# A change to a kernel

A Trainium2 kernel in Tile. Each change is traced through the code before it is run; then its result is given, and at the end why.

## The inputs

From the reference program:

~~~python
kernel_name = 'mk_xattn_ffn_d1_seqx_r4_3b9cda'
~~~

The reference program's inputs, by name, type and shape:

~~~text
x: float32 [8, 256, 512]
ctx_2048: float32 [8, 256, 512]
mask_Bx1x2048_fk1: float32 [8, 1, 512]
L0_xattn_Wq: float32 [256, 256]
L0_xattn_bq: float32 [256]
L0_xattn_Wk: float32 [256, 256]
L0_xattn_bk: float32 [256]
L0_xattn_Wv: float32 [256, 256]
L0_xattn_bv: float32 [256]
L0_ffn_router_w: float32 [8, 512]
L0_ffn_shared_gate: float32 [352, 512]
L0_ffn_shared_up: float32 [352, 512]
L0_ffn_shared_down: float32 [512, 352]
L0_ffn_w_gate: float32 [8, 352, 512]
L0_ffn_w_up: float32 [8, 352, 512]
L0_ffn_w_down: float32 [8, 512, 352]
~~~

## The kernel

This version passes the check below. Parts that the changes do not touch are left out, as marked.

~~~python
from collections import deque
from contextlib import ExitStack
import concourse.bass as bass
import concourse.tile as tile
from concourse import mybir
from concourse.masks import make_identity, make_upper_triangular
from concourse._compat import with_exitstack
F32 = mybir.dt.float32
BF16 = mybir.dt.bfloat16
I32 = mybir.dt.int32
AF = mybir.ActivationFunctionType
ALU = mybir.AluOpType
AX = mybir.AxisListType
PSUM = bass.MemoryType.PSUM
P = 128
B, C, T = 8, 256, 512
HEADS, HD = 16, 16
E, I = 8, 352
NKC = T // P
ICH = [(0, 128), (128, 128), (256, 96)]
ECH = [(0, 128), (128, 128), (I - 128, 128)]
BIG = 1.0e6
EPS = 1e-5
NG = 4
NSTEP = 4
NB = B - 1
ROWS = 2 * NB * P
NT = 2 * 2 * NB + E - 1
# ... lines 29 to 46 left out
    w_up: bass.AP,
    w_down: bass.AP,
    out: bass.AP,
):
    nc = tc.nc
    ctx.enter_context(tc.manual_schedule())
    def pool(name, bufs, **kw):
        return ctx.enter_context(tc.tile_pool(name=name, bufs=bufs, **kw))
    const = pool("const", 1)
    wts = pool("wts", 1)
    one = pool("one", 1)
# ... lines 58 to 68 stand in the diff
        if turn[0]:
            nc.vector.tensor_copy(dst, ps)
        else:
            nc.scalar.copy(dst, ps)
    S = {}
    def load_batch(b, queues=None):
        q1, q2 = queues or (nc.sync, nc.sync)
        xt = two.tile([P, 2, T], F32, tag="x", name=f"x{b}")
        q1.dma_start(out=xt, in_=x[b].rearrange("(h p) t -> p h t", p=P))
        mb = one.tile([P, T], F32, tag="mb", name=f"mb{b}")
        q2.dma_start(out=mb, in_=mask[b, 0].partition_broadcast(P))
        ct = one.tile([P, 2, T], F32, tag="ctx", name=f"ctx{b}")
# ... lines 81 to 87 stand in the diff
    load_batch(0, (nc.sync, nc.scalar))
    wk_nat, wv_nat = load_square(Wk), load_square(Wv)
    ident = const.tile([P, P], F32, name="ident")
# ... lines 91 to 97 stand in the diff
        for a in range(2):
            row = NG * side + 2 * a
            nc.scalar.dma_start(out=bnat[row : row + 2, :, a, :], in_=by_group[a])
    alpha = const.tile([P, 2, 2, NG // 2], F32, name="alpha")
    beta = const.tile([P, 2, 2], F32, name="beta")
    mine = const.tile([P, 2], F32, name="mine")
    pt = ps_m.tile([P, 2, 2, NG // 2], F32, tag="mm", name="pt")
    nc.tensor.transpose(
        pt.rearrange("p s a c -> p (s a c)"), bnat.rearrange("r j a d -> r (j a d)"), ident[: 2 * NG, : 2 * NG]
    )
    nc.vector.tensor_scalar(alpha[:, 0], pt[:, 0], 0.25, None, ALU.mult)
    nc.vector.tensor_copy(alpha[:, 1], pt[:, 1])
    for a in range(2):
        r = HD * (1 - a)
        R0, R1, R2 = (rowis[:, r + i : r + i + 1] for i in range(3))
        nc.vector.tensor_reduce(mine[:, a : a + 1], rowis[:, HD * a : HD * a + HD], AX.X, ALU.add)
        nc.vector.tensor_scalar(beta[:, 0, a : a + 1], R0, -BIG, None, ALU.mult)
        nc.vector.tensor_add(beta[:, 1, a : a + 1], R0, R1)
        for R, big in ((R1, -BIG), (R0, BIG)):
            nc.vector.scalar_tensor_tensor(
                alpha[:, 0, a], R.to_broadcast([P, 2]), big, alpha[:, 0, a], ALU.mult, ALU.add
# ... lines 119 to 128 left out
    before = const.tile([P, P], BF16, name="before")
    make_upper_triangular(nc, before, 1.0, diag=False)
# ... lines 131 to 133 left out
    upto = const.tile([P, E, E], F32, name="upto")
    nc.gpsimd.memset(upto, 0.0)
    for e in range(E):
        nc.gpsimd.memset(base0[:, e : e + 1], float(ROWS * e))
        nc.gpsimd.memset(upto[:, e, : e + 1], 1.0)
    tv = const.tile([P, NT], F32, name="tv")
    nc.gpsimd.iota(tv, [[1, NT]], channel_multiplier=0, allow_small_or_imprecise_dtypes=True)
    HIT = const.tile([P, NB, 2, 2, E], F32, name="HIT")
    POS = const.tile([P, NB, 2, 2], F32, name="POS")
    WT = const.tile([P, NB, 2, 2], F32, name="WT")
    HZ = []
    for i in range(2):
        HZ.append(const.tile([P, I], BF16, name=f"hz{i}"))
    bvb = const.tile([P, C], F32, name="bvb")
    NM = []
    for i in range(2):
        nm = const.tile([P, NSTEP, P], F32, name=f"nm{i}")
        nc.gpsimd.memset(nm, 0.0)
        NM.append(nm)
    xs = dram.tile([E * ROWS, T], BF16, name="xs")
    gu16 = dram.tile([E, 2, I, T], BF16, name="gu16")
    d16 = dram.tile([E, T, I], BF16, name="d16")
    ys = dram.tile([NT * P, T], F32, name="ys")
    ACC = [[dram.tile([P, T], F32, name=f"accd{b}_{tt}") for tt in range(2)] for b in range(NB)]
    WqT = wts.tile([P, 2, 2, 4, 2, HD], F32, name="WqT")
    WkT = wts.tile([P, 2, 2, 4, 2, HD], F32, name="WkT")
    WvT = wts.tile([P, 2, C], F32, name="WvT")
    def turn_square(nat):
        pt = ps_m.tile([P, 2, 2, P], F32, tag="mm", name="pt")
        for kc in range(2):
            for oh in range(2):
                nc.tensor.transpose(pt[:, kc, oh, :], nat[:, oh, kc * P : (kc + 1) * P], ident)
        return pt.rearrange("p k o c -> p k (o c)")
    guT = wts.tile([P, E, 2, NKC, I], BF16, name="guT")
    dT = wts.tile([P, E, 3, T], BF16, name="dT")
# ... lines 169 to 175 stand in the diff
            nc.tensor.transpose(pt[:, kc, :], nat[:, kc * P : (kc + 1) * P], ident[:E, :E])
        nc.vector.tensor_copy(sguT[:, 1, :, I:], pt)
# ... lines 178 to 184 stand in the diff
                for kc in range(NKC):
                    nc.tensor.transpose(pt[:, kc, :n], nat[:n, kc * P : (kc + 1) * P], ident[:n, :n])
# ... lines 187 to 193 stand in the diff
                for ic, (i0, n) in enumerate(ICH):
                    nc.tensor.transpose(pt[:n, ic, :], nat[:, i0 : i0 + n], ident)
                cols = slice(hc * P, (hc + 1) * P)
                evacuate(dst[:, 0:2, cols], pt[:, 0:2, :])
                evacuate(dst[: ICH[2][1], 2, cols], pt[: ICH[2][1], 2, :])
            return go
        def of(gate, up, down, gu, d):
            for m, W in ((0, gate), (1, up)):
                for ic in range(3):
                    yield lambda W=W, m=m, ic=ic: up_rows(W, gu[:, m], ic)
            for hc in range(NKC):
                yield lambda hc=hc: down_rows(down, d, hc)
        todo = list(of(shared_gate, shared_up, shared_down, sguT, sdT))
        ahead = deque()
        def one_more():
            while todo and len(ahead) < 3:
                ahead.append(todo.pop(0)())
            ahead.popleft()()
        return [(0.5, one_more)] * len(todo)
    def expert_weights():
# ... lines 214 to 217 left out
        def turned(e, i):
            if i < 2:
                nc.sync.dma_start_transpose(out=guT[:, e, i], in_=gu16[e, i])
            else:
                nc.sync.dma_start_transpose(out=dT[:, e, 0:2], in_=d16[e, :, : 2 * P])
                nc.sync.dma_start_transpose(out=dT[:, e, 2], in_=d16[e, :, I - P :])
                nc.gpsimd.memset(dT[: 3 * P - I, e, 2], 0.0)
        return [[lambda e=e, i=i, f=f: f(e, i) for e in range(E) for i in range(3)] for f in (cast, turned)]
    def norm_stats(row):
        mv = four.tile([P, 2], F32, tag="mv", name="mv")
        st = two.tile([P, 6], F32, tag="st", name="st")
        nc.vector.bn_stats(st, row)
        nc.vector.bn_aggr(mv, st)
        ve = two.tile([P, 1], F32, tag="ve", name="ve")
        nc.vector.tensor_scalar(ve, mv[:, 1:2], EPS, None, ALU.add)
        rs = four.tile([P, 1], F32, tag="rs", name="rs")
        nc.gpsimd.tensor_tensor(rs, ve, mhalf, ALU.pow)
        return mv, rs
    def mask_context(b):
        s = S[b]
        for i in range(2):
            nc.gpsimd.tensor_mul(s["ctx"][:, i, :], s["ctx"][:, i, :], s["mb"])
    def start_stats(b, i):
        s = S[b]
        s["stats", i] = norm_stats(s["x"][:, i, :])
    def start_norm(b, engine):
        s = S[b]
# ... lines 245 to 251 stand in the diff
        if only in (None, 0):
            V = two.tile([P, 4, HEADS // 2, 3, HD], F32, tag="V", name=f"V{b}")
            nc.gpsimd.memset(V[:, :, :, 1, :].rearrange("p s h d -> p (s h) d"), 1.0)
            S[b]["V"] = V
        V = S[b]["V"]
        ct = S[b]["ctx"]
        by_pair = lambda t: t.rearrange("p (h o d) -> p o h d", o=2, d=HD)
        for sc in range(4) if only is None else [only]:
            ps = ps_m.tile([P, C], F32, tag="mm", name="psv")
            for kc in range(2):
                nc.tensor.matmul(
                    ps, ct[:, kc, sc * P : (sc + 1) * P], WvT[:, kc, :], start=(kc == 0), stop=(kc == 1)
                )
            for odd in range(2):
                nc.vector.scalar_tensor_tensor(
                    V[:, sc, :, 2 * odd, :],
                    by_pair(bvb)[:, odd], mcol[:, b * 4 + sc : b * 4 + sc + 1], by_pair(ps)[:, odd],
                    ALU.mult, ALU.add,
                )
    QK = {}
    EXTRA = {}
    def extra_rows(G, side, engine):
        b, g = divmod(G, NG)
        if True:
            for a in range(2):
                t = three.tile([P, T], F32, tag="extra", name=f"extra{side}_{G + a}")
                engine.tensor_scalar(
                    t, S[b]["mb"], alpha[:, side, a, g // 2 : g // 2 + 1], beta[:, side, a : a + 1],
                    ALU.mult, ALU.add,
                )
                EXTRA[G + a, side] = t
    def project_qk(G, side):
        b, g = divmod(G, NG)
        W, rhs = ((WqT, S[b]["xm"]), (WkT, S[b]["ctx"]))[side]
        ps = ps_m.tile([P, T], F32, tag="mm", name="psk" if side else "psq")
        for kc in range(2):
            nc.tensor.matmul(
                ps, W[:, kc, g // 2].rearrange("p j a d -> p (j a d)"), rhs[:, kc, :],
                start=(kc == 0), stop=(kc == 1),
            )
        for a in range(2):
            t = four.tile([P, T], F32, tag="qk"[side], name=f"{'qk'[side]}{G + a}")
            nc.vector.scalar_tensor_tensor(
                t, ps, mine[:, a : a + 1], EXTRA.pop((G + a, side)), ALU.mult, ALU.add
            )
            QK.setdefault(G + a, []).append(t)
    def row_max(G, tci, half, tag="s1"):
        q, k = QK[G]
        ps = ps_s.tile([P, 2, T], F32, tag=tag, name=tag)
        for jj in range(2):
            r = slice(32 * (2 * half + jj), 32 * (2 * half + jj) + 32)
            nc.tensor.matmul(ps[:, jj, :], q[r, tci * P : (tci + 1) * P], k[r, :], start=True, stop=True)
        c0 = 64 * half + HD * (1 - G % 2) + 2
        nc.vector.reduce_max(NM[G % 2][:, tci, c0 : c0 + 33 : 32], ps, axis=AX.X)
    def take_max(G):
        q, _ = QK[G]
        ps = ps_m.tile([P, T], F32, tag="mm", name="psn")
        for tci in range(NSTEP):
# ... lines 310 to 312 left out
    def exp_scores(G, sc, half):
        q, k = QK[G]
        if (G, sc) not in ET:
            ET[G, sc] = {}
        ps = ps_s.tile([P, 2, T], F32, tag="s2", name="s2")
        for jj in range(2):
            r = slice(32 * (2 * half + jj), 32 * (2 * half + jj) + 32)
            nc.tensor.matmul(ps[:, jj, :], k[r, sc * P : (sc + 1) * P], q[r, :], start=True, stop=True)
        e = three.tile([P, 2, T], F32, tag="e", name="e")
        nc.scalar.activation(e, ps, AF.Exp)
        ET[G, sc][half] = e
    AVT = {}
    def attend(G, sc):
        b, g = divmod(G, NG)
        V = S[b]["V"]
        if sc == 0:
            AVT[G] = ps_av.tile([P, T], F32, tag="av", name="av")
        et = ET.pop((G, sc))
        for j in (2, 3, 0, 1):
            nc.tensor.matmul(
                AVT[G][32 * j : 32 * j + 32, :],
                V[:, sc, 2 * g + j // 2, j % 2 : j % 2 + 2, :].rearrange("p o d -> p (o d)"),
                et[j // 2][:, j % 2, :],
                start=(sc == 0),
                stop=(sc == NSTEP - 1),
            )
    UT = {}
    def divide_copy(G):
        u = one.tile([P, T], F32, tag="u", name=f"u{G}")
        nc.scalar.copy(u, AVT.pop(G))
        UT[G] = u
    OT = {}
    def divide(G):
        b, g = divmod(G, NG)
        u = UT.pop(G)
        ps = ps_m.tile([P, NSTEP, P], F32, tag="mm", name="psd")
        for tci in range(NSTEP):
            nc.tensor.transpose(ps[:, tci, :], u[:, tci * P : (tci + 1) * P], ident)
        if g % 2 == 0:
            OT[b, g // 2] = one.tile([P, NSTEP, 2, 4, HD], F32, tag="O", name=f"O{G}")
        blocks = ps.rearrange("p c (h k d) -> p (c h) k d", k=4, d=HD)
        rd = two.tile([P, 2 * NSTEP, 2, 1], F32, tag="rd16", name="rd")
        nc.vector.reciprocal(rd[:, :, :, 0], blocks[:, :, 1:3, 0])
        m = mcol[:, 4 * b : 4 * b + 4].rearrange("p (c o) -> p c o", o=1)
        by_c = rd.rearrange("p (c h) o x -> p c (h o x)", h=2)
        nc.vector.tensor_mul(by_c, by_c, m.to_broadcast([P, NSTEP, 4]))
        for o in range(2):
            nc.vector.tensor_mul(
                OT[b, g // 2][:, :, g % 2, o::2, :],
                ps.rearrange("p c (h k d) -> p c h k d", k=4, d=HD)[:, :, :, 3 * o, :],
                rd.rearrange("p (c h) o x -> p c h o x", h=2)[:, :, :, o, :].to_broadcast([P, NSTEP, 2, HD]),
            )
    def residual(b, tt):
        s = S[b]
        ps = ps_m.tile([P, T], F32, tag="mm", name="psx")
# ... lines 368 to 374 stand in the diff
        S[b]["tstats", tt] = norm_stats(S[b]["acc", tt])
    def token_norm(b, tt):
        s = S[b]
# ... lines 378 to 384 stand in the diff
    def late(tag):
        if tag not in LATE:
            LATE[tag] = one.tile([P, 4, T], BF16, tag=tag, name="late_" + tag)
        return LATE[tag]
    def turn_tokens(b, tt):
# ... lines 390 to 396 stand in the diff
        for kc in range(NKC):
            nc.tensor.transpose(ps[:, kc, :], xn[:, kc * P : (kc + 1) * P], ident)
        cols = slice(tt * P, (tt + 1) * P)
        nc.scalar.copy(s["xT"][:, :, cols], ps)
        if b >= NB:
            nc.gpsimd.tensor_copy(s["xTb"][:, :, cols], s["xT"][:, :, cols])
        else:
            s["xnb", tt] = two.tile([P, T], BF16, tag="xnb", name="xnb")
            nc.gpsimd.tensor_copy(s["xnb", tt], xn)
    def route(b):
        sm = lambda nm, n=E: one.tile([P, 2, n], F32, tag="r_" + nm, name=nm)
# ... lines 408 to 410 left out
        def logits():
            ps = ps_m.tile([P, 2, E], F32, tag="mm", name="psr")
            for tt in range(2):
                nc.tensor.transpose(ps[:, tt, :], S[b]["logT"][:, tt * P : (tt + 1) * P], ident[:E, :E])
# ... lines 415 to 421 left out
        def weights():
# ... lines 423 to 426 left out
        def pick(i):
            left = t["w"] if i == 0 else t["left"]
            best = sm("best", 1)
            t[i] = hit = HIT[:, b, i] if b < NB else sm(f"hit{i}")
# ... lines 431 to 433 left out
        def first(i):
            first, hit = sm("first", 1), t[i]
            nc.vector.reduce_max(first[:, :, 0], hit, axis=AX.X)
            nc.vector.tensor_tensor(hit, hit, wide(first), ALU.is_equal)
            if i == 0:
                t["left"] = sm("left")
                nc.vector.scalar_tensor_tensor(t["left"], hit, -2.0, t["w"], ALU.mult, ALU.add)
        def combine():
            nc.vector.tensor_add(t[0], t[0], t[1])
            comb16 = one.tile([P, 2, E], BF16, tag="r_comb16", name="comb16")
            nc.vector.tensor_mul(comb16, t["w"], t[0])
            comb = sm("comb")
            nc.vector.tensor_scalar(comb, comb16, 0.5, None, ALU.mult)
            S[b]["comb"] = comb
        def of_choice(x):
            return x.rearrange("p (o t) e -> p o t e", o=1).to_broadcast([P, 2, 2, E])
        def share():
            w16 = one.tile([P, 2, E], BF16, tag="r_comb16", name="comb16")
            nc.vector.tensor_copy(w16, t["w"])
            part = one.tile([P, 2, 2, E], F32, tag="r_part", name="part")
            nc.vector.scalar_tensor_tensor(part, HIT[:, b], 0.5, of_choice(w16), ALU.mult, ALU.mult)
            nc.vector.reduce_sum(WT[:, b], part, axis=AX.X)
            t["h16"] = h16 = one.tile([P, 2, E], BF16, tag="r_h16", name="h16")
            nc.vector.tensor_add(h16, t[0], t[1])
        def count():
            h16 = t["h16"]
            ps = ps_m.tile([P, 3, E], F32, tag="mm", name="psc")
            nc.tensor.matmul(ps[:, 0], before, h16[:, 0], start=True, stop=True)
            nc.tensor.matmul(ps[:, 1], before, h16[:, 1], start=True, stop=False)
# ... lines 463 to 467 left out
            nc.vector.tensor_tensor(
                row, ps[:, 0:2], start.rearrange("p (o e) -> p o e", o=1).to_broadcast([P, 2, E]), ALU.add
            )
            NEXT[0] = two.tile([P, E], F32, tag="r_next", name="next")
            nc.vector.tensor_add(NEXT[0], start, ps[:, 2])
        def place():
            part = one.tile([P, 2, 2, E], F32, tag="r_part", name="part")
            nc.vector.tensor_mul(part, HIT[:, b], of_choice(t["row"]))
            nc.vector.reduce_sum(POS[:, b], part, axis=AX.X)
            at = two.tile([P, 2, 2], I32, tag="r_at", name="at")
            nc.vector.tensor_copy(at, POS[:, b])
            for tt in range(2):
                for i in range(2):
                    nc.gpsimd.indirect_dma_start(
                        xs[:, :], bass.IndirectOffsetOnAxis(ap=at[:, i, tt : tt + 1], axis=0),
                        S[b]["xnb", tt][:, :], None,
                    )
        return [
            (0.15, logits), (0.0, shift), (0.0, weights), (0.0, lambda: pick(0)), (0.0, lambda: first(0)),
            (0.0, lambda: pick(1)), (0.0, lambda: first(1)),
        ] + ([(0.0, share), (0.4, count), (0.0, place)] if b < NB else [(0.0, combine)])
    NEXT = [base0]
    M = {}
    def expert_map():
        sm = lambda nm, n: one.tile([P] + n, F32, tag="m_" + nm, name=nm)
# ... lines 493 to 495 left out
        def tiles():
            n = t["n"] = sm("n", [E])
            nc.vector.tensor_sub(n, NEXT[0], base0)
            full = sm("wide", [E, 2 * NB])
            thr = row8(tv[:, : 2 * NB]).to_broadcast([P, E, 2 * NB])
            nc.vector.tensor_scalar(n, n, 1.0 / P, None, ALU.mult)
            nc.vector.tensor_tensor(full, col(n).to_broadcast([P, E, 2 * NB]), thr, ALU.is_gt)
            nc.vector.reduce_sum(n, full, axis=AX.X)
        def ends():
            part = sm("part", [E, E])
            nc.vector.tensor_mul(part, upto, row8(t["n"]).to_broadcast([P, E, E]))
            t["end"] = end = sm("end", [E])
            nc.vector.reduce_sum(end, part, axis=AX.X)
            t["shift"] = shift = sm("shift", [E])
            nc.vector.tensor_sub(shift, end, t["n"])
            nc.vector.scalar_tensor_tensor(shift, shift, float(P), base0, ALU.mult, ALU.subtract)
        def experts():
            t["past"] = past = sm("wide", [NT, E - 1])
            nc.vector.tensor_tensor(
                past, row8(t["end"][:, : E - 1]).to_broadcast([P, NT, E - 1]),
# ... lines 516 to 519 left out
            M["e"] = ei = one.tile([P, NT], I32, tag="m_ei", name="ei")
            nc.vector.tensor_copy(ei, e)
        def rows():
# ... lines 523 to 528 left out
            nc.vector.scalar_tensor_tensor(r, tv, float(P), r, ALU.mult, ALU.subtract)
            M["row"] = ri = one.tile([P, NT], I32, tag="m_ri", name="ri")
            nc.vector.tensor_scalar(ri, r, float((E * ROWS) - P), None, ALU.min)
        def back():
            flat = "p b i t -> p (b i t)"
            part = sm("wide", [4 * NB, E])
            nc.vector.tensor_mul(
                part, HIT.rearrange("p b i t e -> p (b i t) e"), row8(t["shift"]).to_broadcast([P, 4 * NB, E])
            )
            y = sm("y", [4 * NB])
            nc.vector.reduce_sum(y, part, axis=AX.X)
            M["y"] = yi = one.tile([P, NB, 2, 2], I32, tag="m_yi", name="yi")
            nc.vector.tensor_add(yi.rearrange(flat), y, POS.rearrange(flat))
        return [(0.0, f) for f in (tiles, ends, experts, rows, back)]
    def expert_tiles():
# ... lines 544 to 546 left out
        def registers(what, t, engine, most):
            if t % PIECE == 0:
                n = min(PIECE, NT - t)
                _, rs = nc.values_load_multi_w_load_instructions(
                    M[what][0:1, t : t + n], engines=(engine,), min_val=0, max_val=most
                )
                M[what, engine] = {**M.get((what, engine), {}), **{t + i: r for i, r in enumerate(rs)}}
            return M[what, engine][t]
        def fetch(t):
            if t < NT:
                row = registers("row", t, mybir.EngineType.SP, E * ROWS - P)
                XT[t] = late("ctx")[:, t % 4, :].rearrange("p (k n) -> p k n", n=P)
                nc.sync.dma_start_transpose(out=XT[t], in_=xs[bass.ds(row, P), :])
# ... lines 560 to 567 stand in the diff
                        ps, xT[:, kc, :], guT[:, bass.ds(e, 1), m, kc, :].rearrange("p o i -> p (o i)"),
                        start=(kc == 0), stop=(kc == NKC - 1),
                    )
            th = two.tile([P, I], F32, tag="th", name="eth")
            nc.scalar.activation(th, pg, AF.Tanh, scale=0.5)
# ... lines 573 to 579 stand in the diff
            evacuate(HT[t], ps)
# ... lines 581 to 593 stand in the diff
        for t in range(NT + 2):
            if t == 0:
                todo.append((0.0, lambda: [fetch(i) for i in range(AHEAD)]))
            if t < NT:
                todo.append((1.3, lambda t=t: gate_up_of(t)))
            if 2 <= t:
                todo.append((0.7, lambda t=t: down_of(t - 2)))
            if 1 <= t <= NT:
                todo.append((0.2, lambda t=t: turn_h(t - 1)))
# ... lines 603 to 609 stand in the diff
            for g, i in ((both[:, 0, :], 0), (both[:, 1, :], 1)):
                nc.gpsimd.indirect_dma_start(
                    g, None, ys[:, :], bass.IndirectOffsetOnAxis(ap=M["y"][:, b, i, tt : tt + 1], axis=0)
                )
        def add(b, tt):
            a, *gs = S[b].pop(("back", tt))
            for i, g in enumerate(gs):
                nc.vector.scalar_tensor_tensor(a, g, WT[:, b, i, tt : tt + 1], a, ALU.mult, ALU.add)
            nc.sync.dma_start(out=out[b, tt * P : (tt + 1) * P, :], in_=a)
        tiles = [(b, tt) for b in range(NB) for tt in range(2)]
        todo = [lambda: fetch(*tiles[0])]
        for this, nxt in zip(tiles, tiles[1:] + [None]):
            def go(this=this, nxt=nxt):
                if nxt:
                    fetch(*nxt)
# ... lines 625 to 631 stand in the diff
        def product(ps, m, ic, more=0):
# ... lines 633 to 644 stand in the diff
            t["th"] = th
        def first():
            nc.vector.scalar_tensor_tensor(hs[e][:, 0:2, :], t["th"], 1.0, t[1], ALU.add, ALU.mult)
# ... lines 648 to 655 stand in the diff
            nc.vector.scalar_tensor_tensor(hs[e][:n, 2, :], th[:n, :], 1.0, t["gu"][:n, 1, :], ALU.add, ALU.mult)
# ... lines 657 to 739 stand in the diff
    for nat, dst, scale in ((wq_nat, WqT, 0.25), (wk_nat, WkT, 1.0)):
        pt = turn_square(nat)
        for kc in range(2):
            for a in range(2):
                by_row = pt[:, kc, :].rearrange("p (c a j d) -> p c a j d", c=2, a=2, j=4)[:, :, a]
                at = dst[:, kc, :, :, a, :]
                if scale == 1.0:
                    nc.scalar.copy(at, by_row)
                else:
                    nc.scalar.mul(at, by_row, scale)
# ... lines 750 to 756 stand in the diff
    nc.tensor.transpose(pt, mnat, ident[: B * 4, : B * 4])
    nc.vector.tensor_copy(mcol, pt)
    nc.sync.dma_start(out=bvb, in_=bv.partition_broadcast(P))
    project_qk(0, 0)
    extra_rows(0, 1, nc.vector)
    project_qk(0, 1)
    for r in range(8 + LEAD):
        row_max(r // 8, r % 8 // 2, r % 2, ("s1", "s2")[r % 2])
        if r % 2 == 1 and r < 8:
            project_v(0, r // 2)
        if r == 7:
            take_max(0)
        if r == 0:
# ... lines 770 to 775 stand in the diff
    nc.gpsimd.memset(blank, 0.0)
    def clear(e):
        nc.sync.dma_start(
# ... lines 779 to 803 stand in the diff
                st, half = divmod(h, 2)
                R = 8 * (G + 1) + h + LEAD
# ... lines 806 to 831 stand in the diff
                if g == 1 and h in (2, 3) and b + 1 < B:
# ... lines 833 to 844 stand in the diff
    def some(n):
        for _ in range(min(n, len(behind))):
            behind.popleft()()
    attend(last - 1, NSTEP - 1)
    divide_copy(last - 1)
    some(3)
    divide(last - 1)
    some(3)
    residual(B - 1, 1)
    token_stats(B - 1, 1)
    some(3)
    token_norm(B - 1, 1)
# ... lines 857 to 863 stand in the diff
    for _, go in back:
        go()
_INS = [
    "x", "ctx_2048", "mask_Bx1x2048_fk1",
    "L0_xattn_Wq", "L0_xattn_bq", "L0_xattn_Wk", "L0_xattn_bk", "L0_xattn_Wv", "L0_xattn_bv",
    "L0_ffn_router_w", "L0_ffn_shared_gate", "L0_ffn_shared_up", "L0_ffn_shared_down",
    "L0_ffn_w_gate", "L0_ffn_w_up", "L0_ffn_w_down",
]
_OUTS = [((B, C, T), "float32")]
def kernel(**inputs):
    import numpy as _np
# ... lines 875 to 880 left out
    for name in _INS:
        a = _np.ascontiguousarray(inputs[name])
        arrays[f"in_{name}_dram"] = a
        args.append(nc.dram_tensor(f"in_{name}_dram", a.shape, _mybir.dt.from_np(a.dtype), kind="ExternalInput").ap())
    for i, (shape, dtype) in enumerate(_OUTS):
        dt = _mybir.dt.from_np(_np.dtype(dtype))
        args.append(nc.dram_tensor(f"out_{i}_dram", shape, dt, kind="ExternalOutput").ap())
# ... lines 888 to 892 left out
~~~

## The check

Each version is built for the chip and then run in the instruction-level simulator with its race detector on. The run must end, and the outputs must be finite and agree with the reference within bounds. A version can fail by a data race, a semaphore race, a deadlock, NaN or inf, wrong values, a read of memory that it has not written, or a refusal by the build. The simulator fills memory that was never written with NaN and refuses most reads of bytes that still belong to an earlier tile. Tile gives a tile its slot at its first write; tiles of one tag take their slots in the order in which the code first writes them, while other ready work may be reordered; a deadlock over slots is found when the kernel is built.

## Change 1, to the kernel above

~~~diff
--- before.py
+++ after.py
@@ -58,11 +58,17 @@
     two = pool("two", 2)
     three = pool("three", 3)
     four = pool("four", 4)
-    six = pool("six", 6)
+    five = pool("five", 5)
     dram = pool("dram", 1, space=bass.MemoryType.DRAM)
     ps_s = pool("ps_s", 1, space=PSUM)
     ps_av = pool("ps_av", 1, space=PSUM)
-    ps_m = pool("ps_m", 3, space=PSUM)
+    ps_m = pool("ps_m", 2, space=PSUM)
+    ring = [0]
+    def bank(shape, dt, name, own=False):
+        ring[0] = (ring[0] + 1) % 3
+        if own or ring[0] == 0:
+            return ps_m.tile(shape, dt, tag="long", name=name, bufs=1)
+        return ps_m.tile(shape, dt, tag="mm", name=name)
     turn = [0]
     def evacuate(dst, ps):
         turn[0] ^= 1
@@ -81,7 +87,7 @@
         q1.dma_start(out=ct, in_=src[b].rearrange("(h p) t -> p h t", p=P))
         S[b] = {"x": xt, "mb": mb, "ctx": ct}
     def load_square(W):
-        nat = six.tile([P, 2, C], F32, tag="acc", name="wnat")
+        nat = five.tile([P, 2, C], F32, tag="acc", name="wnat")
         nc.scalar.dma_start(out=nat, in_=W.rearrange("(o p) c -> p o c", p=P))
         return nat
     wq_nat = load_square(Wq)
@@ -91,7 +97,7 @@
     make_identity(nc, ident)
     rowis = const.tile([P, 32], F32, name="rowis")
     nc.vector.tensor_reduce(rowis, ident.rearrange("p (j r) -> p r j", j=4), AX.X, ALU.add)
-    bnat = six.tile([2 * NG, 4, 2, HD], F32, tag="acc", name="bnat")
+    bnat = five.tile([2 * NG, 4, 2, HD], F32, tag="acc", name="bnat")
     nc.vector.memset(bnat, 0.0)
     for side, bias in enumerate((bq, bk)):
         by_group = bias.rearrange("(c a j d) -> a c j d", a=2, j=4, d=HD)
@@ -169,7 +175,7 @@
     sguT = wts.tile([P, 2, NKC, I + E], F32, name="sguT")
     sdT = wts.tile([P, 3, T], F32, name="sdT")
     def load_router():
-        nat = six.tile([E, T], F32, tag="acc", name="wnat")
+        nat = five.tile([E, T], F32, tag="acc", name="wnat")
         nc.sync.dma_start(out=nat, in_=router_w)
         pt = ps_m.tile([P, NKC, E], F32, tag="mm", name="pt")
         for kc in range(NKC):
@@ -178,7 +184,7 @@
     def weight_thunks():
         def up_rows(W, dst, ic):
             i0, n = ICH[ic]
-            nat = six.tile([P, T], F32, tag="acc", name="wnat")
+            nat = five.tile([P, T], F32, tag="acc", name="wnat")
             nc.sync.dma_start(out=nat[:n, :], in_=W[i0 : i0 + n, :])
             def go():
                 pt = ps_m.tile([P, NKC, P], F32, tag="mm", name="pt")
@@ -187,7 +193,7 @@
                 evacuate(dst[:, :, i0 : i0 + n], pt[:, :, :n])
             return go
         def down_rows(W, dst, hc):
-            nat = six.tile([P, I], F32, tag="acc", name="wnat")
+            nat = five.tile([P, I], F32, tag="acc", name="wnat")
             nc.sync.dma_start(out=nat, in_=W[hc * P : (hc + 1) * P, :])
             def go():
                 pt = ps_m.tile([P, 3, P], F32, tag="mm", name="pt")
@@ -245,7 +251,7 @@
         s["xm"] = xm = one.tile([P, 2, T], F32, tag="xm", name=f"xm{b}")
         for i in range(2):
             mv, rs = s["stats", i]
-            nc.vector.tensor_scalar(xm[:, i, :], s["x"][:, i, :], mv[:, 0:1], rs, ALU.subtract, ALU.mult)
+            engine.tensor_scalar(xm[:, i, :], s["x"][:, i, :], mv[:, 0:1], rs, ALU.subtract, ALU.mult)
         for i in range(2):
             engine.tensor_mul(xm[:, i, :], xm[:, i, :], s["mb"])
     def project_v(b, only=None):
@@ -368,7 +374,7 @@
         O = OT.pop((b, tt)).rearrange("p c g j d -> p c (g j d)")
         for tci in range(NSTEP):
             nc.tensor.transpose(ps[:, tci * P : (tci + 1) * P], O[:, tci, :], ident)
-        acc = six.tile([P, T], F32, tag="acc", name=f"acc{b}_{tt}")
+        acc = five.tile([P, T], F32, tag="acc", name=f"acc{b}_{tt}")
         nc.vector.tensor_add(acc, s["x"][:, tt, :], ps)
         s["acc", tt] = acc
     def token_stats(b, tt):
@@ -378,7 +384,7 @@
         acc = s["acc", tt]
         mv, rs = s.pop(("tstats", tt))
         xn = one.tile([P, T], F32, tag="rd", name="xn")
-        nc.vector.tensor_scalar(xn, acc, mv[:, 0:1], rs, ALU.subtract, ALU.mult)
+        nc.gpsimd.tensor_scalar(xn, acc, mv[:, 0:1], rs, ALU.subtract, ALU.mult)
         nc.gpsimd.tensor_add(acc, acc, xn)
         s["xn", tt] = xn
     LATE = {}
@@ -390,7 +396,7 @@
         s = S[b]
         xn = s.pop(("xn", tt))
         if tt == 0:
-            s["xT"] = one.tile([P, NKC, C], F32, tag="xT", name=f"xT{b}")
+            s["xT"] = two.tile([P, NKC, C], F32, tag="xT", name=f"xT{b}")
             if b >= NB:
                 s["xTb"] = late("xm")[:, 0:2, :].rearrange("p a (k c) -> p (a k) c", c=C)
         ps = ps_m.tile([P, NKC, P], F32, tag="mm", name="pst")
@@ -560,8 +566,8 @@
         def gate_up_of(t):
             e = registers("e", t, mybir.EngineType.PE, E - 1)
             xT = XT.pop(t)
-            pg = ps_m.tile([P, I], F32, tag="mm", name="eg")
-            pu = ps_m.tile([P, I], F32, tag="mm", name="eu")
+            pg = bank([P, I], F32, "eg")
+            pu = bank([P, I], F32, "eu")
             for kc in range(NKC):
                 for m, ps in ((0, pg), (1, pu)):
                     nc.tensor.matmul(
@@ -573,7 +579,7 @@
             nc.vector.scalar_tensor_tensor(HZ[t % 2], th, 1.0, pu, ALU.add, ALU.mult)
             fetch(t + AHEAD)
         def turn_h(t):
-            ps = ps_m.tile([P, 3, P], BF16, tag="mm", name="pht")
+            ps = bank([P, 3, P], BF16, "pht")
             for ic, (i0, n) in enumerate(ECH):
                 nc.tensor.transpose(ps[:, ic, :], HZ[t % 2][:, i0 : i0 + n], identb)
             HT[t] = two.tile([P, 3, P], BF16, tag="hT", name="hT")
@@ -581,13 +587,13 @@
         def down_of(t):
             e = M["e", mybir.EngineType.PE][t]
             ht = HT.pop(t)
-            ps = ps_m.tile([P, T], F32, tag="mm", name="ey")
+            ps = bank([P, T], F32, "ey")
             for ic in range(3):
                 nc.tensor.matmul(
                     ps, ht[:, ic, :], dT[:, bass.ds(e, 1), ic, :].rearrange("p o t -> p (o t)"),
                     start=(ic == 0), stop=(ic == 2),
                 )
-            y = six.tile([P, T], F32, tag="acc", name="ey")
+            y = five.tile([P, T], F32, tag="acc", name="ey")
             nc.scalar.copy(y, ps)
             nc.sync.dma_start(out=ys[t * P : (t + 1) * P, :], in_=y)
         todo = []
@@ -603,7 +609,7 @@
         return todo
     def gather_back():
         def fetch(b, tt):
-            a = six.tile([P, T], F32, tag="acc", name="back")
+            a = five.tile([P, T], F32, tag="acc", name="back")
             nc.sync.dma_start(out=a, in_=ACC[b][tt])
             both = two.tile([P, 2, T], F32, tag="x", name="yg")
             S[b]["back", tt] = a, both[:, 0, :], both[:, 1, :]
@@ -625,7 +631,7 @@
                 add(*this)
             todo.append(go)
         return [(0.0, f) for f in todo]
-    def gate_up(get, gu, dt, tag, hs, e, b):
+    def gate_up(get, gu, dt, tag, hs, e, b, own=False):
         t = {}
         chunks = ICH if e is None else ECH
         unit = 0.44 if dt == BF16 else 1.72
@@ -633,12 +639,12 @@
             i0, n = chunks[ic]
             n += more
             xT = get()
-            for kc in range(NKC):
-                nc.tensor.matmul(
+            return [
+                lambda kc=kc: nc.tensor.matmul(
                     ps, gu[:, m, kc, i0 : i0 + n], xT[:, kc, :], start=(kc == 0), stop=(kc == NKC - 1)
                 )
-        def whole(m):
-            t[m] = ps_m.tile([P, 2, C], F32, tag="mm", name="pg" if m == 0 else "pu")
+                for kc in range(NKC)
+            ]
         def gate():
             th = two.tile([P, 2, C], F32, tag="th", name="th")
             nc.scalar.activation(th, t[0], AF.Tanh, scale=0.5)
@@ -648,8 +654,9 @@
         n = chunks[2][1]
         def rest(m):
             if m == 0:
-                t["gu"] = ps_m.tile([P, 2, C], F32, tag="mm", name="pgu")
-            product(t["gu"][:n, m, :], m, 2) if e is not None or m == 0 else product(t["gu"][: n + E, m, :], m, 2, E)
+                hs[e] = two.tile([P, 3, C], dt, tag="h" + tag, name="h", bufs=1 if dt == F32 else 2)
+                t["gu"] = bank([P, 2, C], F32, "pgu", own)
+            return product(t["gu"][:n, m, :], m, 2) if e is not None or m == 0 else product(t["gu"][: n + E, m, :], m, 2, E)
         def last():
             th = two.tile([P, C], F32, tag="th", name="th")
             nc.scalar.activation(th[:n, :], t["gu"][:n, 0, :], AF.Tanh, scale=0.5)
@@ -657,83 +664,108 @@
             if e is None:
                 S[b]["logT"] = logT = one.tile([E, C], F32, tag="logT", name="logT")
                 nc.scalar.copy(logT, t["gu"][n : n + E, 1, :])
-        def part(m, ic, *more):
-            def go():
-                if ic == 0:
-                    whole(m)
-                product(t[m][:, ic, :], m, ic)
-                for f in more:
-                    f()
-            return unit, go
-        def begin():
-            hs[e] = two.tile([P, 3, C], dt, tag="h" + tag, name="h", bufs=1 if dt == F32 else 2)
-            rest(0)
-        return [
-            (unit, begin), (unit, lambda: (rest(1), last())),
-            part(0, 0), part(0, 1, gate), part(1, 0), part(1, 1, first),
-        ]
-    def down(b, h, d, e, tt):
+        def part(m, ic):
+            if ic == 0:
+                t[m] = bank([P, 2, C], F32, "pg" if m == 0 else "pu", own)
+            return product(t[m][:, ic, :], m, ic)
+        def fine(begin, end=None):
+            todo = []
+            def go(kc):
+                if kc == 0:
+                    todo.extend(begin())
+                todo[kc]()
+                if kc == NKC - 1 and end:
+                    end()
+            return [(unit / NKC, lambda kc=kc: go(kc)) for kc in range(NKC)]
+        return (
+            fine(lambda: rest(0)) + fine(lambda: rest(1), last)
+            + fine(lambda: part(0, 0)) + fine(lambda: part(0, 1), gate)
+            + fine(lambda: part(1, 0)) + fine(lambda: part(1, 1), first)
+        )
+    def down(b, get, d, e, tt, own=False):
         s = S[b]
-        ps = ps_m.tile([P, T], F32, tag="mm", name="psy")
-        for ic, (i0, n) in enumerate(ICH if e is None else ECH):
+        t = {}
+        chunks = ICH if e is None else ECH
+        def go(ic):
+            i0, n = chunks[ic]
+            if ic == 0:
+                t[0] = bank([P, T], F32, "psy", own)
             nc.tensor.matmul(
-                ps, h[:n, ic, tt * P : (tt + 1) * P], d[:n, ic, :], start=(ic == 0), stop=(ic == 2)
+                t[0], get()[:n, ic, tt * P : (tt + 1) * P], d[:n, ic, :], start=(ic == 0), stop=(ic == 2)
             )
-        acc = s["acc", tt]
-        scale = 0.5 if e is None else s["comb"][:, tt, e : e + 1]
-        nc.vector.scalar_tensor_tensor(acc, ps, scale, acc, ALU.mult, ALU.add)
-    def ffn_units(b):
+            if ic == 2:
+                acc = s["acc", tt]
+                scale = 0.5 if e is None else s["comb"][:, tt, e : e + 1]
+                nc.vector.scalar_tensor_tensor(acc, t[0], scale, acc, ALU.mult, ALU.add)
+        return [(0.86 if e is None else 0.22, lambda ic=ic: go(ic)) for ic in range(3)]
+    def shared_units(b, own):
         hs = {}
+        units = gate_up(lambda: S[b]["xT"], sguT, F32, "s", hs, None, b, own)
+        for tt in range(2):
+            units += down(b, lambda: hs[None], sdT, None, tt, own)
+            if b < NB:
+                def keep(tt=tt):
+                    nc.sync.dma_start(out=ACC[b][tt], in_=S[b]["acc", tt])
+                us, go = units.pop()
+                units.append((us, lambda go=go, keep=keep: (go(), keep())))
+        return units
+    def dense_units(b):
+        hs = {}
+        def joined(parts, n):
+            return [
+                (sum(us for us, _ in parts[i : i + n]), lambda i=i: [go() for _, go in parts[i : i + n]])
+                for i in range(0, len(parts), n)
+            ]
         def gu_of(e):
-            if e is None:
-                return gate_up(lambda: S[b]["xT"], sguT, F32, "s", hs, e, b)
-            return gate_up(lambda: S[b]["xTb"], guT[:, e], BF16, "", hs, e, b)
+            return joined(gate_up(lambda: S[b]["xTb"], guT[:, e], BF16, "", hs, e, b), NKC)
         def down_of(e):
-            d = sdT if e is None else dT[:, e]
-            cost = 2.6 if e is None else 0.66
-            return [(cost, lambda tt=tt: down(b, hs[e], d, e, tt)) for tt in range(2)]
+            return joined(down(b, lambda: hs[e], dT[:, e], e, 0) + down(b, lambda: hs[e], dT[:, e], e, 1), 3)
         def store(tt):
             nc.sync.dma_start(out=out[b, tt * P : (tt + 1) * P, :], in_=S[b]["acc", tt])
-        def keep(tt):
-            nc.sync.dma_start(out=ACC[b][tt], in_=S[b]["acc", tt])
         short = deque(route(b))
-        def mixed(parts):
-            todo = []
-            for i, part in enumerate(parts):
-                todo.append(part)
-                if i >= 1:
-                    for _ in range(2 if i >= 2 else 1):
-                        if short:
-                            todo.append(short.popleft())
-            return todo + list(short)
-        if b < NB:
-            d = down_of(None)
-            return mixed(gu_of(None) + [(d[tt][0], lambda tt=tt: (d[tt][1](), keep(tt))) for tt in range(2)])
-        units = [None] + list(range(E))
-        todo = mixed(gu_of(None) + down_of(None) + gu_of(0) + gu_of(1))
-        for before, e in zip(units[1:], units[3:]):
-            todo += down_of(before) + gu_of(e)
-        todo += down_of(units[-2])
-        last = down_of(units[-1])
-        todo += [
-            (last[tt][0], lambda tt=tt: (last[tt][1](), store(tt))) for tt in range(2)
-        ]
+        fine = shared_units(b, False)
+        units = joined(fine[:24], NKC) + joined(fine[24:], 3) + gu_of(0) + gu_of(1)
+        todo = []
+        for i, part in enumerate(units):
+            todo.append(part)
+            if i >= 1:
+                for _ in range(2 if i >= 2 else 1):
+                    if short:
+                        todo.append(short.popleft())
+        for e in range(E):
+            d = down_of(e)
+            if e == E - 1:
+                d = [(us, lambda tt=tt, go=go: (go(), store(tt))) for tt, (us, go) in enumerate(d)]
+            todo += d + (gu_of(e + 2) if e + 2 < E else [])
         return todo
     last = B * NG
     LEAD = 2
     STEPS = 8 * NG
-    def fixed(g, h):
-        us = 1.3 + 0.45 + (1.8 if g % 2 == 0 and h in (2, 4) else 0) + (0.45 if g == 1 and h >= 4 else 0)
-        return us + (0.5 if h in (1, 6) or g % 2 == 0 and h in (4, 7) else 0)
+    SHARED = [
+        (8, 1), (9, 3), (10, 1), (11, 3),
+        (13, 3), (15, 3), (17, 2),
+        (23, 3), (24, 1), (25, 2), (27, 2),
+        (29, 1), (31, 2), (STEPS + 1, 1), (STEPS + 4, 1), (STEPS + 7, 1),
+    ]
+    SOONER = [
+        (8, 2), (9, 3), (10, 3), (11, 4), (12, 1), (13, 3), (14, 1), (15, 4), (16, 3),
+        (17, 1), (18, 1), (19, 2), (20, 2),
+    ]
+    def spread(plan, items, at):
+        items = [go for _, go in items]
+        for n, count in at:
+            while len(plan) <= n:
+                plan.append([])
+            for _ in range(count):
+                plan[n].append(items.pop(0))
+        assert not items
     def deal(plan, items, first, end):
-        room = [max(0.3, 3.5 - fixed(*divmod(n, 8))) for n in range(first, end)]
-        upto = [sum(room[: i + 1]) / sum(room) for i in range(len(room))]
-        total, us, n = sum(x for x, _ in items), 0.0, 0
+        total, us, n = sum(x for x, _ in items), 0.0, first
         for x, go in items:
             us += x
-            while n + 1 < len(room) and us > upto[n] * total + 0.01:
+            while n + 1 < end and us > (n + 1 - first) / (end - first) * total + 0.01:
                 n += 1
-            plan[first + n].append(go)
+            plan[n].append(go)
     for i in range(2):
         start_stats(0, i)
     extra_rows(0, 0, nc.vector)
@@ -750,7 +782,7 @@
     nc.scalar.copy(WvT, turn_square(wv_nat))
     start_norm(0, nc.vector)
     mask_context(0)
-    mnat = six.tile([B * 4, P], F32, tag="acc", name="mnat")
+    mnat = five.tile([B * 4, P], F32, tag="acc", name="mnat")
     nc.sync.dma_start(out=mnat, in_=mask.rearrange("b o (c p) -> (b o c) p", p=P))
     mcol = const.tile([P, B * 4], F32, name="mcol")
     pt = ps_m.tile([P, B * 4], F32, tag="mm", name="pt")
@@ -770,6 +802,7 @@
             load_router()
     weights = weight_thunks()
     casts, turns = expert_weights()
+    V_AT = [(1, 4), (2, 4), (3, 2), (3, 4)]
     KEPT = 3
     behind = []
     blank = two.tile([P, T], BF16, tag="xnb", name="blank")
@@ -779,25 +812,33 @@
             out=xs[e * ROWS : (e + 1) * ROWS, :].rearrange("(n p) t -> p n t", p=P),
             in_=blank.rearrange("p (o t) -> p o t", o=1).to_broadcast([P, ROWS // P, T]),
         )
+    later = []
     for b in range(B):
-        plan = [[] for _ in range(STEPS)]
+        plan = later + [[] for _ in range(STEPS - len(later))]
         if b == 0:
-            deal(plan, [(1.0, lambda e=e: clear(e)) for e in range(E)], 8, STEPS)
-            deal(plan, weights, 0, STEPS)
+            spread(plan, [(1.0, lambda e=e: clear(e)) for e in range(E)], [(3 * e + 8, 1) for e in range(E)])
+            spread(plan, weights, [(n, 1) for n in (7, 11, 13, 15, 16, 23, 24, 27, 29, 31)])
         if 1 <= b <= 4:
             for n in range(6):
                 plan[5 * n + 1].append(casts.pop(0))
         if 2 <= b <= 5:
             for n in range(6):
                 plan[5 * n + 3].append(turns.pop(0))
+        if 0 < b:
+            short = route(b - 1)
         if 0 < b < B - 1:
-            deal(plan, ffn_units(b - 1), 7, 22)
+            spread(plan, short, [(n, 1) for n in range(13, 23)])
+            spread(plan, shared_units(b - 1, True), SHARED)
         elif b == B - 1:
-            deal(plan, ffn_units(b - 1), 7, 15)
-            deal(plan, expert_map(), 14, 17)
+            spread(plan, short, [(12, 2), (13, 2), (14, 2), (15, 2), (16, 1), (17, 1)])
+            spread(plan, expert_map(), [(17, 1), (18, 2), (19, 1), (27, 1)])
+            spread(plan, shared_units(b - 1, True), SOONER)
             tiles = expert_tiles()
             behind = tiles[-3 * KEPT - 3 :]
-            deal(plan, tiles[: -3 * KEPT - 3], 17, STEPS)
+            plan[20].append(tiles.pop(0)[1])
+            deal(plan, tiles[: -3 * KEPT - 3], 21, STEPS)
+        later = plan[STEPS:]
+        plan = plan[:STEPS]
         for g in range(NG):
             G = NG * b + g
             for h in range(8):
@@ -806,26 +847,20 @@
                 if R // 8 < last:
                     row_max(R // 8, (R % 8) // 2, R % 2)
                 exp_scores(G, st, 1 - half)
+                if half == 0 and st > 0:
+                    attend(G, st - 1)
+                if G > 0 and h == 0:
+                    attend(G - 1, NSTEP - 1)
+                    divide_copy(G - 1)
                 if h == 8 - LEAD and G + 1 < last:
                     take_max(G + 1)
-                if half == 0 and st > 0:
-                    attend(G, st - 1)
                 if G > 0:
                     pb, pg = divmod(G - 1, NG)
-                    if h == 0:
-                        attend(G - 1, NSTEP - 1)
-                        divide_copy(G - 1)
-                    elif h == 1:
+                    if h == 1:
                         divide(G - 1)
-                    elif h == 4 and pg % 2 == 1:
-                        residual(pb, pg // 2)
-                    elif h == 5 and pg % 2 == 1:
-                        token_stats(pb, pg // 2)
-                    elif h == 6 and pg % 2 == 1:
-                        token_norm(pb, pg // 2)
-                    elif h == 7 and pg % 2 == 1:
-                        turn_tokens(pb, pg // 2)
-                if g == 0 and h == 5 and b + 1 < B:
+                    elif pg % 2 == 1:
+                        {2: residual, 4: token_stats, 5: token_norm, 7: turn_tokens}.get(h, lambda *_: None)(pb, pg // 2)
+                if g == 0 and h == 6 and b + 1 < B:
                     load_batch(b + 1)
                 if g == 1 and h == 0 and b + 1 < B:
                     mask_context(b + 1)
@@ -833,12 +868,12 @@
                     start_stats(b + 1, h - 2)
                 if g == 1 and h == 5 and b + 1 < B:
                     start_norm(b + 1, nc.gpsimd)
-                if g == 1 and h >= 4 and b + 1 < B:
-                    project_v(b + 1, h - 4)
+                if (g, h) in V_AT and b + 1 < B:
+                    project_v(b + 1, V_AT.index((g, h)))
                 if g % 2 == 0 and h in (0, 2) and G + 2 < last:
                     extra_rows(G + 2, h // 2, nc.gpsimd)
-                if g % 2 == 0 and h in (2, 4) and G + 2 < last:
-                    project_qk(G + 2, h // 2 - 1)
+                if g % 2 == 0 and h in (3, 5) and G + 2 < last:
+                    project_qk(G + 2, (h - 3) // 2)
                 for go in plan[8 * g + h]:
                     go()
     behind = deque(go for _, go in behind)
@@ -857,7 +892,7 @@
     some(99)
     turn_tokens(B - 1, 1)
     back = deque(gather_back())
-    for us, go in ffn_units(B - 1):
+    for us, go in dense_units(B - 1):
         go()
         if us > 0.3 and back:
             back.popleft()[1]()
~~~

### Trace

1. The hunks in order.
 - Pools: `six` becomes `five` (tag `acc`, 2 KiB slots). `ps_m` goes from 3 buffers to 2, and `bank()` adds tag `long` with `bufs=1`.
 - `wnat`, `bnat`, `mnat`, `acc`, `y` and `back` are renamed onto `five`.
 - `start_norm` and `token_norm` move a `tensor_scalar` to GpSimd. `xT` goes from one buffer to two.
 - Expert tiles take PSUM from `bank`. `gate_up` and `down` are split into single matmuls.
 - `ffn_units` becomes `shared_units` and `dense_units`. `deal` is rewritten, and `spread`, `SHARED`, `SOONER` and `later` are new.
 - In the main loop, attend moves before take_max, residual to h=2, stats to 4, norm to 5, load_batch to 6, project_v to `V_AT`, and project_qk to 3 and 5.

2. PSUM space. `s1` and `s2` are `[P, 2, T]` F32, two banks each, so 4. `av` takes 1, `mm` 2 and `long` 1, giving 8, the bank count the Trainium skill states. Every `mm`/`long` tile is at most 2 KiB. It fits.

3. SBUF. `acc` loses 2048 bytes and `xT` gains 4·256·4 = 4096, so net growth is 2 KiB. The total cannot be formed because declarations are left out.

4. Plan counts.
 - `shared_units` yields 24 + 3 + 3 = 30 items.
 - `SHARED`: 8 (steps 8–11), 8 (13–17), 8 (23–27), then 1+2+1+1+1 = 6, total 30.
 - `SOONER`: 2+3+3+4+1+3+1+4+3 = 24, then 1+1+2+2 = 6, total 30.
 - Weights: 6 up + 4 down = 10 against 10 steps. Clears: 8 against 8.
 - Route: 10 against `range(13, 23)`, and 2+2+2+2+1+1. Expert map: 5 against 1+2+1+1.
 - No assert fires. `later` carries steps 33, 36 and 39 to steps 1, 4 and 7 of the next block.

5. Is `xT` complete and still alive? `turn_tokens(b-1, 1)` runs at block b step 7, and the first `rest(0)` at step 8. Gate/up ends with item 24 at step 27, while `turn_tokens(b, 0)` writes the next `xT` at step 23. Two generations overlap, and `two.tile(... tag="xT"` holds both. In block 7 gate/up ends at step 16.

6. `logT`: item 8 runs `last` at step 11, and `logits` is at 13. In block 7 they are 10 and 12. `place` is at step 22, before the next `xnb` write at 23. `blank` holds one of two `xnb` slots until step 29 of block 0, where only `xnb(0,0)` needs the other.

7. Does `long` with one slot wedge? With `own=True` the order is pgu, pg, pu, psy, psy. `last` reads pgu before `part(0, 0)` writes pg, `gate` reads pg before pu, `first` reads pu before the first psy, and the accumulate into `acc` reads each psy before the next. Every release precedes the next claim in the code. Expert tiles reach `long` only from step 21, while `SOONER` ends at 20.

8. Two groups share bank pgu. Gate's four matmuls finish before up's `start=True`. That start clears bits over the bank, not data, as the Trainium skill's PSUM page says; gate never accumulates again. The same holds for pg's halves. Matmuls interleaved between the kc steps go to other banks, since no other tile takes `long` meanwhile.

9. Is `mm` with two slots enough? `project_qk`, `divide`, `residual`, `take_max`, `project_v` and the weight thunks each read their tile out within the call. `gate_up_of` holds pg and pu, and three consecutive `bank` calls use `long` once. In `dense_units` one gate/up tile may stay open across a short route item. Never three.

10. Is `acc` with five slots enough? acc(b-1,0) lives until item 27, step 31. acc(b-1,1) lives until step 7 of the next block. acc(b,0) starts at step 18 and acc(b,1) at step 2. The peak is four. In block 0 at most three `wnat` are ahead beside acc(0,0).
 If slots rotated strictly, acc(1,0) would be fifth after acc(0,0), following w8, w9, w10 and acc(0,1), and would wait on step 31. Tile allocates from a free pool, so four live tiles leave one free. In the tail acc(7,0), acc(7,1) and two `back` tiles make four, plus transient `y`.

11. `extra` has three slots. At g even, h=2, the second side-1 tile is the fourth live one, so it waits on GpSimd until VectorE consumes side 0. That now happens at h=3, after the plan items of step h=2. Can VectorE or TensorE need later GpSimd work before then?
 - Step 2 carries no item. Step 18 carries `pick(1)` and a `turned` item with a GpSimd `memset` on `dT`.
 - Nothing on the way to project_qk reads that `dT`. The projection's `xm` comes from GpSimd at step 13, ahead in that queue.
 - Block 7 has no g=2 extra because G+2 < last is false.
 - The body of `pick` is partly left out, so a GpSimd operation there cannot be excluded from print. The printed neighbours in `first` are VectorE. No printed cycle exists.

12. QK timing: `row_max` of G+2 begins at h=6 (R = 8(G+2)), while q is ready at h=3 and k at h=5. Four slots hold G..G+3. `take_max(G+1)` at h=6 reads `NM[(G+1)%2]`, completed at h=5; that step's `row_max` writes the other array.

13. `load_batch(b+1)` at step 6: the last `mb(b)` read is at step 2, the last `ctx(b)` read is project_qk at step 5, and x(b-1) is last read in residual at step 2. `xm(b+1)` at step 13 follows the last `xm(b)` read at step 3. `project_v` ends at step 28, and part 0 at step 12 allocates V first. V(b-1) is last used at step 0.

14. Attend: at h=0 the third `e` tile is written, then attend(G-1,3) frees two, then divide_copy frees `av`; `av` is reclaimed at h=2. `divide` at h=1 completes O, and `residual` at h=2 reads it before the next O at the following group. Stats at 4, norm at 5 and turn at 7 remain in order.

15. GpSimd `tensor_scalar` with two per-partition pointers: `extra_rows` uses that form with `engine` set to `nc.gpsimd`, and all operands are SBUF. No PSUM operand is involved.

16. Closures. `product` returns lambdas with bound `kc`, and `n` is local to that call. `hs[e]` is created in `rest(0)` before `last` writes it. `down` reads `hs` lazily. `joined` splits 24 by 4 and 6 by 3. `combine` is placed by unit index 5, well before `down_of(0)`. `keep` follows item ic=2. The single `hs` slot is free at step 7, and its new write comes at step 11.

17. Expert map: `place` at 17 precedes `tiles` in the same list; `experts` is at 18, `rows` at 19, fetch at 20 and gate_up from 21. `back` at 27 precedes `gather_back`. `late("ctx")` first claims its slot at step 20, after ctx(7)'s last read at step 5.

18. Weighing: nothing printed breaks. The riskiest new access is the accumulation spread across steps in the single `long` bank, closed by `tag="long", name=name, bufs=1` with `own=True` for every interleaved shared unit. The remaining doubts are a slot cycle through the unseen part of `pick` and the 2 KiB of SBUF. The forecast is a pass.

Verdict before the run: it passes the check (chance of passing: 82 in 100).

### Result

The version passed the check. It also gave the right result on a Trainium2 chip.

## Why change 1 passed

A near version deadlocked:

~~~text
DeadlockException: Deadlock detected!
Tile eg_5904 (needed by I-5906, InstMatmult from kernel.py::573) is waiting for a slot of tag 'long' of pool 'ps_m' (bufs=1); all of that tag's slots are held by psy_5667.
If the tiles on a line above must be live at the same time, raise bufs= for their tag or give some of them another tag.
  line 923, in kernel: with _tile.TileContext(nc) as tc:
~~~

From that version to this one:

~~~diff
--- before.py
+++ after.py
@@ -750,5 +750,5 @@
     SOONER = [
         (8, 2), (9, 3), (10, 3), (11, 4), (12, 1), (13, 3), (14, 1), (15, 4), (16, 3),
-        (17, 1), (18, 1), (19, 1), (20, 1), (21, 1), (22, 1),
+        (17, 1), (18, 1), (19, 2), (20, 2),
     ]
     def spread(plan, items, at):
~~~

The tightest place is the single `long` slot at the hand-over from shared units to expert tiles in block 7. `shared_units(b - 1, True)` sends each of its five tiles per block there. The `psy` tile opens at `ic == 0` and is released only after `ic == 2` and the VectorE accumulate.

Seven blocks make 35 `bank` calls. `ring[0]` is then 2, so the first expert tile, `eg`, also draws `long`.

In this version `(19, 2), (20, 2)` issues the last `psy`'s `ic` 0 at step 19 and `ic` 1 and 2 at step 20. `deal(plan, tiles[: -3 * KEPT - 3], 21, STEPS)` starts `gate_up_of(0)` no earlier than step 21.

The near version's `(19, 1), (20, 1), (21, 1), (22, 1)` put those three matmuls at steps 20, 21 and 22. If `gate_up_of(0)` falls at step 21, `eg`'s matmul precedes `ic == 2` on TensorE and waits for a slot that only the later matmul can release. The message names this pair: `eg_5904` waits for `long`, held by `psy_5667`. The Trainium skill says matmuls start and complete in program order. The deciding rule, from the code and the message, is that under `tc.manual_schedule()` a one-slot tile must receive its last matmul before the next claimant's matmul in the code.

The trace in hindsight. The forecast was right. Step 7 decided it: "Expert tiles reach `long` only from step 21, while `SOONER` ends at 20". It did not work out that `eg` draws `long`.

Step 10 is false: "The peak is four." Recounted, acc(b-1,0), acc(b-1,1) and acc(b,0) make three at steps 18 to 31. After acc(b-1,0) ends, acc(b,1) makes three again at steps 2 to 7.

Step 11 is false where it gives step 18 "a `turned` item with a GpSimd `memset` on `dT`". `plan[5 * n + 3]` puts the fourth of a block's six items at step 18. That item has `i` equal to 0 and only transposes into `guT`; the `memset` belongs to `i` equal to 2, at steps 13 and 28.

The pass settles step 3's 2 KiB growth and step 11's possible slot cycle, which rested on left-out lines of `pick`. Step 10's concern over strict rotation is settled too.

To carry over. When matmuls of one PSUM accumulation are spread over a hand-made schedule in a one-slot tag, check that the last matmul and the read that frees the slot are issued before any other claimant of that tag, including claimants chosen by a running counter.
